# A change to a kernel

A Trainium2 kernel in Tile for eight cores. Each change is traced through the code before it is run; then its result is given, and at the end why.

## The inputs

From the reference program:

~~~python
kernel_name = 'mk_conv_preact_d1_conv_nhwc16_r2_6c1e6b'
_drawn_inputs = setup_float32
def setup_float32(seed: int=0):
    np.random.seed(seed)
    _w = jnp.asarray
    def _rec_inputs():
        import jax
        import jax.numpy as jnp
        _gk = jax.random.key(0)
        x = -0.0002928 + 1 * jax.random.normal(jax.random.fold_in(_gk, 1), (8, 256, 32, 16), jnp.float32)
        return x
    x = _rec_inputs()
    def _L0_conv_setup():
        import jax, jax.numpy as jnp
        import numpy as np
        B, S, C_IN, M = (8, 256, 32, 16)
        C_OUT, N_HEADS = (32, 8)
        C_H = C_OUT * N_HEADS
        def _mv_linear(x, W, b):
            return jnp.einsum('oc,bscm->bsom', W, x) + b[None, None, :, None]
        key = jax.random.key(0)
        ks = jax.random.split(key, 9)
        scale = 0.02
        return {'x': jax.random.normal(ks[0], (B, S, C_IN, M), dtype=jnp.float32), 'Wq': jax.random.normal(ks[1], (C_H, C_IN), dtype=jnp.float32) * scale, 'bq': jnp.zeros((C_H,), dtype=jnp.float32), 'Wk': jax.random.normal(ks[2], (C_H, C_IN), dtype=jnp.float32) * scale, 'bk': jnp.zeros((C_H,), dtype=jnp.float32), 'Wv': jax.random.normal(ks[3], (C_H, C_IN), dtype=jnp.float32) * scale, 'bv': jnp.zeros((C_H,), dtype=jnp.float32), 'Wo': jax.random.normal(ks[4], (C_OUT, C_H), dtype=jnp.float32) * scale, 'bo': jnp.zeros((C_OUT,), dtype=jnp.float32)}
    _L0_conv_all = _L0_conv_setup()
    _L0_conv_in = {k: v for k, v in _L0_conv_all.items() if k in ('Wq', 'bq', 'Wk', 'bk', 'Wv', 'bv', 'Wo', 'bo')}
    del _L0_conv_all
    return {'x': x, 'L0_conv_Wq': _L0_conv_in['Wq'], 'L0_conv_bq': _L0_conv_in['bq'], 'L0_conv_Wk': _L0_conv_in['Wk'], 'L0_conv_bk': _L0_conv_in['bk'], 'L0_conv_Wv': _L0_conv_in['Wv'], 'L0_conv_bv': _L0_conv_in['bv'], 'L0_conv_Wo': _L0_conv_in['Wo'], 'L0_conv_bo': _L0_conv_in['bo']}
def setup_float32(seed=0):
    import zlib
    import numpy as np
    out = dict(_drawn_inputs(seed))
    spreads = {'L0_conv_bq': (0.0, 0.388),
     'L0_conv_bk': (0.0, 0.338),
     'L0_conv_bv': (0.0, 0.1),
     'L0_conv_bo': (0.0, 0.1)}
    factors = {'L0_conv_Wq': 8.0, 'L0_conv_Wk': 3.111}
    for name, (base, spread) in spreads.items():
        noise = np.random.default_rng([zlib.crc32(name.encode()), seed]).standard_normal(out[name].shape)
        drawn = base * np.exp(spread * noise) if base else spread * noise
        out[name] = jnp.asarray(drawn.astype(out[name].dtype))
    for name, factor in factors.items():
        out[name] = (out[name] * factor).astype(out[name].dtype)
    return out
def setup_inputs():
    return {k: jnp.asarray(v).astype(jnp.bfloat16) for k, v in setup_float32(0).items()}
~~~

## The kernel

This version passes the check below.

~~~python
from contextlib import ExitStack
import concourse.bass as bass
import concourse.tile as tile
from concourse import mybir
from concourse.libnrt import PhysicalAddress
from concourse.masks import make_identity
from concourse.replica_groups import get_dma_mask_from_physical, logical_to_physical_core_id
BF = mybir.dt.bfloat16
F32 = mybir.dt.float32
I32 = mybir.dt.int32
ALU = mybir.AluOpType
ACT = mybir.ActivationFunctionType
AX = mybir.AxisListType
ENG = mybir.EngineType
EPS = 1e-5
ORDER = """
sum0 sq0 dupk sum1 sq1 dupq st0s wkt msq0 wqt sq3 cen0 st1s v0 sq2 sum23 gra0 av0 wqT1 msq1 cen1 wkT
v1 stat23 wqT0 gmm0 av1 va23 sq5 gra1 tmm0 vb23.D sq6 vc23.D gmm1 wot tev0.A vd23.P sum47 tmm1 pow23
sq7 qk0a sq4 wotc.D qk0b max0a tev1.A qk1 n2.P max0b stat47 exp0a qk2 n3.D va47 exp0b max1 vb47.P
gram2 qk3 vc47.P gm2 vd47.P exp1 max2 pow47 tm2 xt0 max3 te2.A xe0.D n4.P exp2 qk4 r0.D n5.D qk5
n7.D n6.P max4 exp3 gram4 qk6 gm4 max5 exp4 tm4 r1.P gram6 max6 qk7 exp5 gm6 dupv cs0 te4.D cs1 xt2
exp6 csc0 max7 qk8 wos0.P qk9 xe2.D r2.P exp7 max8 wf0 qk10 wb0 tm6 exp8 open max9 fin0 cs2 r3.D y0
xt4 te6.A max10 cs3 send0 exp9 qk11 csc1 xe4.D qk12 wos1.P max11 exp10 qk13 r4.D max12 rcvx0 wf1 cs4
ilx0.P exp11 xt6 wb1 max13 fin1 qk14 exp12 csc2 r5.D y1 qk15 wos2.P stx0 max14 rcvy0 cs5 exp13 send1
wf2 wos3.D ily0.P wb2 max15 fin2 exp14 wf3 wb3 y2 fin3 r6.D xe6.D send2 exp15 cs6 sty0 y3 rcvx1 ra7
wos4.D rcvy1 csa7 ilx1.D send3 wf4 ily1.A rb7 wb4 stx1 wos5.D csb7 rcvx2 fin4 wf5 wos6.D sty1 y4
il2.A wf6 wb5 send4 wb6 fin5 rcvx3 fin6 y5 st2 y6 send5 il3.D send6 st3 il4.D ilb5.A ila5.D st4
ila6.A ilb6.A sta6 stb6
"""
def input_shard_spec():
    return {"x": (None, None, None, ("core_a", "core_b", "hbm"))}
class CopyOnAct:
    def __init__(self, nc):
        self.tensor_copy = nc.scalar.copy
def kernel(tc, ins, outs):
    nc = tc.nc
    x, out = ins["x"], outs[0]
    Wq, Wk, Wv, Wo = (ins["L0_conv_W" + k] for k in "qkvo")
    bq, bk, bv, bo = (ins["L0_conv_b" + k] for k in "qkvo")
    NB = 8
    groups = [(0, 2, (0, 1)), (2, 4, (0, 1)), (4, 5, (0, 1)), (5, 6, (0, 1)), (6, 7, (0, 1)), (7, 8, (0,)), (7, 8, (1,))]
    lo_of, hi_of, ms_of = zip(*groups)
    group_of = {(b, m): gi for gi, (lo, hi, ms) in enumerate(groups) for b in range(lo, hi) for m in ms}
    width = [(hi - lo) * len(ms) for lo, hi, ms in groups]
    with (
        tc.sbuf_pool(name="const", bufs=1) as cp,
        tc.sbuf_pool(name="work", bufs=2) as wp,
        tc.psum_pool(name="pqk", bufs=4) as pqk,
        tc.psum_pool(name="pg", bufs=1) as ppg,
        tc.psum_pool(name="pt", bufs=1) as ppt,
        tc.psum_pool(name="pc", bufs=2) as ppc,
        tc.manual_schedule(engines={ENG.PE, ENG.Activation, ENG.DVE, ENG.Pool, ENG.SP}),
        ExitStack() as stack,
    ):
        x_sb = cp.tile([128, NB, 2, 64], BF, name="x_sb")
        xv = x.rearrange("b (p s) c m -> p b (s c m)", p=128)
        x_dst = x_sb[:].rearrange("p b s f -> p b (s f)")
        wq_in = cp.tile([128, 2, 32], BF, name="wq_in")
        wk_in = cp.tile([128, 2, 32], BF, name="wk_in")
        wv_in = cp.tile([128, 2, 32], BF, name="wv_in")
        wo_in = cp.tile([32, 256], BF, name="wo_in")
        bv_in = cp.tile([128, 2], BF, name="bv_in")
        bo_own = cp.tile([66, 2, 32], BF, name="bo_own")
        warm = cp.tile([1, 2], F32, name="warm")
        wview = lambda w: w.rearrange("(h p) c -> p h c", h=2)
        rows = lambda v, n: v[None, :].to_broadcast([n, 256])
        nc.vector.memset(warm[:], 0.0)
        wkT = cp.tile([66, 256], BF, name="wkT")
        wqT = cp.tile([66, 2, 256], BF, name="wqT")
        blank = cp.tile([128, 512 * max(width)], BF, name="blank")
        nc.vector.memset(wqT[64:66], 0.0)
        nc.vector.memset(bo_own[:], 0.0)
        nc.scalar.activation(out=warm[:, 1:2], in_=warm[:, 0:1], func=ACT.Exp)
        nc.sync.dma_start(out=x_dst[:, 0:2], in_=xv[:, 0:2])
        nc.sync.dma_start(out=wk_in[:], in_=wview(Wk))
        nc.sync.dma_start(out=wq_in[:], in_=wview(Wq))
        nc.sync.dma_start(out=x_dst[:, 2:4], in_=xv[:, 2:4])
        nc.sync.dma_start(out=wkT[64:66], in_=rows(bk, 2))
        nc.sync.dma_start(out=x_dst[:, 4:8], in_=xv[:, 4:8])
        for m in range(2):
            nc.sync.dma_start(out=wqT[64 + m : 65 + m, m], in_=rows(bq, 1))
        nc.sync.dma_start(out=wv_in[:], in_=wview(Wv))
        nc.sync.dma_start(out=wo_in[:], in_=Wo[:, :])
        nc.sync.dma_start(out=bv_in[:], in_=bv.rearrange("(h p) -> p h", h=2))
        for m in range(2):
            nc.sync.dma_start(out=bo_own[64 + m : 65 + m, m], in_=bo[None, :])
        par = cp.tile([66, 66], I32, name="par")
        nc.gpsimd.iota(par[:], pattern=[[1, 66]], base=0, channel_multiplier=1)
        ident = cp.tile([128, 128], BF, name="ident")
        make_identity(nc, ident[:])
        nc.gpsimd.memset(blank[:].bitcast(F32), 0.0)
        avg = cp.tile([128, 128], F32, name="avg")
        nc.vector.memset(avg[:], 1.0 / 16384.0)
        xc = cp.tile([128, NB, 2, 66], BF, name="xc")
        nc.vector.memset(xc[:, :, :, 64:66], 1.0)
        par2 = cp.tile([66, 66], I32, name="par2")
        nc.vector.tensor_scalar(par2[:], par[:], 1, None, op0=ALU.bitwise_and)
        mask = cp.tile([66, 66], F32, name="mask")
        nc.vector.tensor_scalar(mask[:], par2[:], -1.0, 1.0, op0=ALU.mult, op1=ALU.add)
        mone = cp.tile([128, 4], F32, name="mone")
        nc.vector.memset(mone[:], -1.0)
        mhalf = cp.tile([128, NB], F32, name="mhalf")
        nc.vector.memset(mhalf[:], -0.5)
        avs = [cp.tile([66, 1], F32, name=f"av{b}") for b in range(2)]
        for t in avs:
            nc.vector.memset(t[64:66], 1.0)
        y_all = [cp.tile([128, 8, 64 * w], BF, name=f"y_all{gi}") for gi, w in enumerate(width)]
        for t, w in zip(y_all, width):
            nc.sync.dma_start(out=t[:].rearrange("p r f -> p (r f)"), in_=blank[:, 0 : 512 * w])
        junk = cp.tile([128, NB, 128], BF, name="junk")
        st = cp.tile([128, 2, NB], F32, name="st")
        rstd = cp.tile([128, NB], F32, name="rstd")
        v0s = [cp.tile([128, 1], F32, name=f"v0_{b}") for b in range(2)]
        def squares(b):
            nc.scalar.activation(
                out=junk[:, b], in_=x_sb[:, b].rearrange("p s f -> p (s f)"), func=ACT.Square,
                accum_out=st[:, 1, b : b + 1],
            )
        def row_sums(lo, hi):
            nc.vector.tensor_reduce(
                out=st[:, 0, lo:hi], in_=x_sb[:, lo:hi].rearrange("p b s f -> p b (s f)"), axis=AX.X, op=ALU.add
            )
        def stats_pe(lo, hi):
            ps = ppc.tile([128, 2, hi - lo], F32, name="pc")
            nc.tensor.matmul(ps[:], avg[:], st[:, :, lo:hi], start=True, stop=True)
            return ps
        def dup(w_in, w2):
            for h in range(2):
                nc.gpsimd.tensor_copy(
                    out=w2[:, h, 0:64].rearrange("p (c m) -> p c m", m=2),
                    in_=w_in[:, h].unsqueeze(2).to_broadcast([128, 32, 2]),
                )
        def dup_v():
            for m in range(2):
                nc.gpsimd.tensor_copy(out=wv2[:, :, m, m:64:2], in_=wv_in[:])
                nc.gpsimd.tensor_copy(out=wv2[:, :, m, 64 + m], in_=bv_in[:])
        wk2 = cp.tile([128, 2, 64], BF, name="wk2")
        wq2 = cp.tile([128, 2, 64], BF, name="wq2")
        def weight_T(w2):
            ps = pqk.tile([64, 256], BF, name="qk")
            for h in range(2):
                nc.tensor.transpose(ps[:, h * 128 : (h + 1) * 128], w2[:, h, :], ident[:])
            return ps[:]
        wv2 = cp.tile([128, 2, 2, 66], BF, name="wv2")
        nc.gpsimd.memset(wv2[:], 0.0)
        woT = cp.tile([128, 2, 32], BF, name="woT")
        t_sbs, xcTs, pgs, gms, pts, ptxs, stash = {}, {}, {}, {}, {}, {}, {}
        def centre(b, M):
            nc.vector.tensor_scalar(xc[:, b, :, 0:64], x_sb[:, b], M, None, op0=ALU.subtract)
        def normalize(b, eng):
            eng.tensor_scalar(
                xc[:, b, :, 0:64], x_sb[:, b], ms[:, 0, b : b + 1], rstd[:, b : b + 1],
                op0=ALU.subtract, op1=ALU.mult,
            )
        def gram1(pg, i, b):
            for s in range(2):
                a = xc[:, b, s, :]
                nc.tensor.matmul(pg[:, i], a, a, start=(s == 0), stop=(s == 1))
        def gram(b0):
            pg = ppg.tile([66, 2, 66], F32, name="pg")
            for i in range(2):
                gram1(pg, i, b0 + i)
            pgs[b0] = pg
        def gm_stage(b0):
            gm = wp.tile([66, 2, 66], BF, name="gm")
            nc.vector.tensor_tensor(
                out=gm[:], in0=pgs[b0][:], in1=mask[:].unsqueeze(1).to_broadcast([66, 2, 66]), op=ALU.mult
            )
            gms[b0] = gm
        def tm_stage(b0):
            pts[b0] = ppt.tile([66, 2, 256], F32, name="pt")
            for i in range(2):
                nc.tensor.matmul(pts[b0][:, i], gms[b0][:, i], wkT[:], start=True, stop=True)
        def t_evac(b0, eng):
            pt = pts[b0]
            t_sb = wp.tile([66, 2, 256], BF, name="t_sb", bufs=3)
            eng.tensor_copy(out=t_sb[:], in_=pt[:])
            for i in range(2):
                t_sbs[b0 + i] = t_sb[:, i]
        def xcT_pe(b0):
            ptx = ppg.tile([66, 2, 2, 128], BF, name="pg")
            for i in range(2):
                for s in range(2):
                    nc.tensor.transpose(ptx[:, i, s], xc[:, b0 + i, s, :], ident[:])
            ptxs[b0] = ptx
        def xcT_evac(b0, eng):
            xcT = wp.tile([66, 2, 2, 128], BF, name="xcT", bufs=4)
            if b0 == 0:
                for i in range(2):
                    if eng is nc.vector:
                        eng.tensor_scalar(xcT[:, i], ptxs[0][:, i], avs[i][:], None, op0=ALU.mult)
                    else:
                        nc.scalar.activation(out=xcT[:, i], in_=ptxs[0][:, i], func=ACT.Copy, scale=avs[i][:])
            else:
                eng.tensor_copy(out=xcT[:], in_=ptxs[b0][:])
            for i in range(2):
                xcTs[b0 + i] = xcT[:, i]
        def wo_transpose():
            stash["wot"] = ps = ppc.tile([128, 2, 32], BF, name="pc")
            wo_v = wo_in[:].rearrange("o (h p) -> o h p", h=2)
            for h in range(2):
                nc.tensor.transpose(ps[:, h], wo_v[:, h], ident[0:32, 0:32])
        ms = cp.tile([128, 2, NB], F32, name="ms")
        sq = cp.tile([128, NB], F32, name="sq")
        vv = cp.tile([128, NB], F32, name="vv")
        def var_a(ps, lo, hi):
            nc.vector.tensor_copy(out=ms[:, :, lo:hi], in_=ps[:])
        def var_b(lo, hi, eng):
            eng.tensor_tensor(out=sq[:, lo:hi], in0=ms[:, 0, lo:hi], in1=ms[:, 0, lo:hi], op=ALU.mult)
        def var_c(lo, hi, eng):
            eng.tensor_tensor(out=vv[:, lo:hi], in0=ms[:, 1, lo:hi], in1=sq[:, lo:hi], op=ALU.subtract)
        def var_d(lo, hi, eng):
            eng.tensor_scalar(vv[:, lo:hi], vv[:, lo:hi], 0.0, EPS, op0=ALU.max, op1=ALU.add)
        def rstd_of(lo, hi):
            nc.gpsimd.tensor_tensor(out=rstd[:, lo:hi], in0=vv[:, lo:hi], in1=mhalf[:, lo:hi], op=ALU.pow)
        qks, nms, es, rss = {}, {}, {}, {}
        def qk_stage(u):
            b, m = divmod(u, 2)
            qk = pqk.tile([128, 2, 256], F32, name="qk")
            dst = [qk[:, h] for h in range(2)]
            qks[u] = [(qk, 2), dst]
            for h in range(2):
                nc.tensor.matmul(
                    dst[h], wqT[:, m, h * 128 : (h + 1) * 128], t_sbs[b], start=True, stop=True
                )
        def max_half(u, i):
            qk, w = qks[u][i]
            nm = wp.tile([128, w], F32, name=f"nm{w}", bufs=4)
            nc.vector.tensor_reduce(out=nm[:], in_=qk[:], axis=AX.X, op=ALU.max, negate=True)
            nms.setdefault(u, []).extend(nm[:, i : i + 1] for i in range(w))
        def max_stage(u):
            max_half(u, 0)
        def exp_half(u, h):
            b, m = divmod(u, 2)
            j = 2 * m + h
            if j == 0:
                es[b] = wp.tile([128, 4, 256], BF, name="e", bufs=3)
                rss[b] = wp.tile([128, 4], F32, name="rs", bufs=3)
            nc.scalar.activation(
                out=es[b][:, j], in_=qks[u][-1][h], func=ACT.Exp, bias=nms[u][h],
                accum_out=rss[b][:, j : j + 1],
            )
        def exp_stage(u):
            for h in range(2):
                exp_half(u, h)
        pcs, woss, wbs, rs, cs_sbs = {}, {}, {}, {}, {}
        def r_stage(b, ms=(0, 1), eng=nc.vector):
            n = 2 * len(ms)
            rt = wp.tile([128, n], BF, name=f"r{n}")
            with nc.allow_low_precision("softmax weights feed a bf16 matmul"):
                if eng is nc.vector:
                    eng.reciprocal(out=rt[:], in_=rss[b][:, 2 * ms[0] : 2 * ms[0] + n])
                else:
                    eng.tensor_tensor(out=rt[:], in0=rss[b][:], in1=mone[:], op=ALU.pow)
            for m in ms:
                rs[b, m] = rt[:, 2 * (m - ms[0]) : 2 * (m - ms[0]) + 2]
        def colsum_stage(b, ms=(0, 1)):
            gi = group_of[b, ms[0]]
            if gi not in pcs:
                if ms == (1,):
                    pcs[gi] = pqk.tile([128, 512], F32, name="qk")
                else:
                    pcs[gi] = ppc.tile([128, 512], F32, name="pc")
            cs = pcs[gi][:, 0 : 2 * width[gi]].rearrange("p (b m k) -> p b m k", m=len(ms), k=2)
            for i, m in enumerate(ms):
                for k in range(2):
                    for h in range(2):
                        nc.tensor.matmul(
                            cs[:, b - lo_of[gi], i, k : k + 1], es[b][:, 2 * m + h, k * 128 : (k + 1) * 128],
                            rs[b, m][:, h : h + 1], start=(h == 0), stop=(h == 1),
                        )
        def cs_copy(gi):
            cs_sbs[gi] = wp.tile([128, 2 * width[gi]], F32, name="cs_sb")
            nc.vector.tensor_copy(out=cs_sbs[gi][:], in_=pcs[gi][:, 0 : 2 * width[gi]])
        def wos_stage(gi):
            w = width[gi]
            wos = wp.tile([128, w, 2, 32], BF, name=f"wos{w}")
            eng, cs = nc.vector, pcs[gi][:, 0 : 2 * w]
            if gi in cs_sbs:
                eng, cs = nc.gpsimd, cs_sbs[gi][:]
            eng.tensor_tensor(
                out=wos[:],
                in0=woT[:].unsqueeze(1).to_broadcast([128, w, 2, 32]),
                in1=cs.rearrange("p (a k) -> p a k", k=2).unsqueeze(3).to_broadcast([128, w, 2, 32]),
                op=ALU.mult,
            )
            woss[gi] = wos
        def wf_of(gi):
            return pcs[gi][0:66, 16 : 16 + 32 * width[gi]]
        def wf_stage(gi):
            lo, hi, ms = groups[gi]
            wf = wf_of(gi).rearrange("p (b m o) -> p b m o", b=hi - lo, m=len(ms))
            wos = woss[gi][:].rearrange("p (b m) k o -> p b m k o", m=len(ms))
            for i, m in enumerate(ms):
                for k in range(2):
                    nc.tensor.matmul(wf[:, :, i], wv2[:, k, m, :], wos[:, :, i, k], start=(k == 0), stop=(k == 1))
        def wb_stage(gi):
            lo, hi, ms = groups[gi]
            n, k = hi - lo, len(ms)
            wb = wp.tile([66, n, 32, k], BF, name=f"wb{n * k}")
            wf = wf_of(gi).rearrange("p (b m o) -> p b m o", b=n, m=k)
            wbv = wb[:].rearrange("p b o m -> p b m o")
            bias = bo_own[:, ms[0] : ms[0] + k]
            nc.vector.tensor_tensor(
                out=wbv, in0=wf, in1=bias.unsqueeze(1).to_broadcast([66, n, k, 32]), op=ALU.add
            )
            wbs[gi] = wb
        def fin_of(gi):
            n = hi_of[gi] - lo_of[gi]
            return pcs[gi][:, 144 : 144 + 64 * width[gi]].rearrange("p (b s f) -> p b s f", b=n, s=2)
        def fin_stage(gi):
            fin, wb = fin_of(gi), wbs[gi]
            for i in range(hi_of[gi] - lo_of[gi]):
                for s in range(2):
                    nc.tensor.matmul(
                        fin[:, i, s], xcTs[lo_of[gi] + i][:, s], wb[:, i].rearrange("p o m -> p (o m)"),
                        start=True, stop=True,
                    )
        def y_stage(gi):
            lo, hi, ms = groups[gi]
            n = hi - lo
            xs = x_sb[:, lo:hi]
            if len(ms) == 1:
                xs = xs.rearrange("p b s (c m) -> p b s c m", m=2)[:, :, :, :, ms[0]]
            nc.vector.tensor_tensor(
                out=y_all[gi][:, 0].rearrange("p (b s f) -> p b s f", b=n, s=2), in0=fin_of(gi), in1=xs, op=ALU.add
            )
        def open_exchange():
            nonlocal cc
            cc = stack.enter_context(
                tc.collective(
                    replica_groups=[list(range(8))], shared_outs=[t[:] for t in y_all], sems=len(groups) + n_pairs + 1,
                )
            )
        n_pairs = sum(w == 4 for w in width)
        def pieces(gi):
            if width[gi] < 4:
                return [(gi, 0, 64 * width[gi])]
            return [(gi, 0, 128), (len(groups) + gi, 128, 256)]
        def receive(arm, dst, sem, acquire):
            others = [
                logical_to_physical_core_id(arm.logical + k, arm.node_id_4, trn_type="TRN2") for k in range(1, 8)
            ]
            inc = sum(get_dma_mask_from_physical(p, dst).bit_count() for p in others)
            cc.wait_inc(sem, inc, acquire=[acquire])
        def receive_piece(gi, i):
            for arm in tc.SwitchCoreId([ENG.Pool], n=512):
                if arm.logical % 8 == 0:
                    dst = logical_to_physical_core_id(arm.logical, arm.node_id_4, trn_type="TRN2")
                    sem, f0, f1 = pieces(gi)[i]
                    receive(arm, dst, cc.sems[sem], y_all[gi][:, :, f0:f1])
        def send(gi):
            for arm in tc.SwitchCoreId([ENG.Pool], n=512):
                r = arm.logical % 8
                dst = logical_to_physical_core_id(arm.logical - r, arm.node_id_4, trn_type="TRN2")
                if r == 0:
                    if gi == 0:
                        cc.wait_entry_barrier(synchronizes=[t[:] for t in y_all])
                    if gi >= len(groups) - 3:
                        receive(arm, dst, cc.sems[gi], y_all[gi][:])
                else:
                    to = PhysicalAddress.from_phys(dst)
                    mask_to_dst = get_dma_mask_from_physical(arm.pa.phys, dst)
                    for sem, f0, f1 in pieces(gi):
                        cc.remote_dma(
                            y_all[gi][:, r, f0:f1], y_all[gi][:, 0, f0:f1], remote_sem=cc.sems[sem], pid=to.pnc,
                            routing_id=to.rid, dma_engine_mask=mask_to_dst, local_sem=cc.sems[-1],
                        )
                    if gi == len(groups) - 1:
                        cc.wait_inc(
                            cc.sems[-1], (len(groups) + n_pairs) * mask_to_dst.bit_count(),
                            acquire_for_writing=[t[:] for t in y_all], block_collective=True,
                        )
        cc = None
        yos = {}
        parts = {"": (0, 2), "x": (0, 2), "y": (2, 4), "a": (0, 1), "b": (1, 2)}
        def interleave(gi, eng, part):
            lo, hi, ms = groups[gi]
            q0, q1 = parts[part]
            n = 2 * (hi - lo)
            if ms != (1,):
                yos[gi, part] = cp.tile([128, q1 - q0, 32, 8, 2], BF, name=f"yo{gi}{part}")
            yo = yos[group_of[lo, 0], part]
            if len(ms) == 1:
                src = y_all[gi][:].rearrange("p r (q c) -> p q c r", q=n)
                dst = yo[:, :, :, :, ms[0]]
            else:
                src = y_all[gi][:].bitcast(F32).rearrange("p r (q c) -> p q c r", q=n)
                dst = yo[:].rearrange("p q c r m -> p q (c r m)").bitcast(F32).rearrange(
                    "p q (c r) -> p q c r", r=8
                )
            def copy():
                for q in range(q0, q1):
                    eng.tensor_copy(out=dst[:, q - q0], in_=src[:, q])
            engine = {id(nc.gpsimd): ENG.Pool, id(nc.vector): ENG.DVE}.get(id(eng), ENG.Activation)
            for arm in tc.SwitchCoreId([engine], n=512):
                if arm.logical % 8 == 0:
                    copy()
        def store(gi, part):
            yo = yos[group_of[lo_of[gi], 0], part]
            q0, q1 = parts[part]
            b = lo_of[gi] + q0 // 2
            for arm in tc.SwitchCoreId([ENG.SP], n=512):
                if arm.logical % 8 == 0:
                    if q1 - q0 == 2:
                        nc.sync.dma_start(
                            out=out[b].rearrange("(p s) c m -> p (s c m)", p=128),
                            in_=yo[:].rearrange("p s c r m -> p (s c r m)"),
                        )
                    else:
                        nc.sync.dma_start(
                            out=out[b].rearrange("(p s) c m -> s p (c m)", s=2)[q0],
                            in_=yo[:].rearrange("p s c r m -> p (s c r m)"),
                        )
        def msq_stage(b):
            stash["msq", b] = msq = cp.tile([128, 1], F32, name=f"msq{b}")
            mean = stash["st", b][:, 0, 0:1]
            nc.vector.tensor_scalar(msq[:], mean, mean, EPS, op0=ALU.mult, op1=ALU.subtract)
        def v_stage(b):
            nc.vector.tensor_scalar(
                v0s[b][:], stash["st", b][:, 1, 0:1], stash["msq", b][:], EPS, op0=ALU.subtract, op1=ALU.max
            )
        def av_stage(b):
            nc.gpsimd.tensor_tensor(
                out=avs[b][0:64], in0=v0s[b][0:64], in1=mhalf[0:64, 0:1], op=ALU.pow
            )
        def gram_first(b):
            stash["pg", b] = pg = ppg.tile([66, 1, 66], F32, name="pg")
            gram1(pg, 0, b)
        def gm_first(b):
            stash["gm", b] = gm = cp.tile([66, 66], BF, name=f"gm0_{b}")
            nc.vector.scalar_tensor_tensor(
                out=gm[:], in0=stash["pg", b][:, 0], scalar=avs[b][:], in1=mask[:], op0=ALU.mult, op1=ALU.mult
            )
        def tm_first(b):
            stash["pt", b] = pt = (ppc if b else ppt).tile([66, 256], F32, name="pc" if b else "pt")
            nc.tensor.matmul(pt[:], stash["gm", b][:], wkT[:], start=True, stop=True)
        def t_first(b, e):
            t0 = cp.tile([66, 256], BF, name=f"t0_{b}")
            if e == "A":
                nc.scalar.activation(out=t0[:], in_=stash["pt", b][:], func=ACT.Copy, scale=avs[b][:])
            else:
                nc.vector.tensor_scalar(t0[:], stash["pt", b][:], avs[b][:], None, op0=ALU.mult)
            t_sbs[b] = t0[:]
        def wq_evac(m):
            nc.scalar.activation(out=wqT[0:64, m], in_=stash["wqt"], func=ACT.Copy, scale=mask[0:64, m : m + 1])
        def qk_half(h):
            half = pqk.tile([128, 1, 256], F32, name="qk")
            qks.setdefault(0, [[]])[-1].append(half[:, 0])
            qks[0].insert(-1, (half, 1))
            nc.tensor.matmul(
                half[:, 0], wqT[:, 0, h * 128 : (h + 1) * 128], t_sbs[0], start=True, stop=True
            )
        copiers = {"A": CopyOnAct(nc), "P": nc.gpsimd, "D": nc.vector}
        on_engine = {}
        todo = dict(
            sum23=lambda: row_sums(2, 4), sum47=lambda: row_sums(4, 8), pow23=lambda: rstd_of(2, 4),
            dupk=lambda: dup(wk_in, wk2), dupq=lambda: dup(wq_in, wq2),
            wkt=lambda: stash.update(wkt=weight_T(wk2)), wqt=lambda: stash.update(wqt=weight_T(wq2)),
            wkT=lambda: nc.scalar.copy(out=wkT[0:64], in_=stash["wkt"]),
            qk0a=lambda: qk_half(0), qk0b=lambda: qk_half(1),
            exp0a=lambda: exp_half(0, 0), exp0b=lambda: exp_half(0, 1),
        )
        for b in range(2):
            todo[f"sum{b}"] = lambda b=b: row_sums(b, b + 1)
            todo[f"st{b}s"] = lambda b=b: stash.update({("st", b): stats_pe(b, b + 1)})
        for lo, hi in ((2, 4), (4, 8)):
            q = f"{lo}{hi - 1}"
            todo["stat" + q] = lambda lo=lo, hi=hi: stash.update({("ms", lo): stats_pe(lo, hi)})
            todo["va" + q] = lambda lo=lo, hi=hi: var_a(stash["ms", lo], lo, hi)
            for name, f in zip("bcd", (var_b, var_c, var_d)):
                on_engine[f"v{name}{q}"] = lambda e, f=f, lo=lo, hi=hi: f(lo, hi, copiers[e])
        for m, letter in enumerate("ab"):
            todo[f"r{letter}7"] = lambda m=m: r_stage(7, (m,))
            todo[f"cs{letter}7"] = lambda m=m: colsum_stage(7, (m,))
        todo["max0a"] = lambda: max_half(0, 0)
        todo["max0b"] = lambda: max_half(0, 1)
        todo["dupv"] = dup_v
        todo["wot"] = wo_transpose
        on_engine["wotc"] = lambda e: copiers[e].tensor_copy(out=woT[:], in_=stash["wot"][:])
        todo["open"] = open_exchange
        todo["pow47"] = lambda: rstd_of(4, 8)
        by_number = dict(
            max=max_stage, exp=exp_stage, qk=qk_stage, gram=gram, gm=gm_stage, tm=tm_stage, xt=xcT_pe,
            cs=colsum_stage, csc=cs_copy, wf=wf_stage, wb=wb_stage, fin=fin_stage,
            y=y_stage, send=send, rcvx=lambda gi: receive_piece(gi, 0), rcvy=lambda gi: receive_piece(gi, 1), sq=squares, msq=msq_stage, v=v_stage, av=av_stage, gra=gram_first,
            gmm=gm_first, tmm=tm_first, wqT=wq_evac, cen=lambda b: centre(b, stash["st", b][:, 0, 0:1]),
        )
        on_engine.update(
            tev=t_first,
            te=lambda b, e: t_evac(b, copiers[e]),
            r=lambda b, e: r_stage(b, eng=copiers[e]),
            wos=lambda gi, e: wos_stage(gi),
            n=lambda b, e: normalize(b, nc.gpsimd if e == "P" else nc.vector),
            xe=lambda b, e: xcT_evac(b, CopyOnAct(nc) if e == "A" else nc.vector),
        )
        for part in parts:
            on_engine["il" + part] = lambda gi, e, part=part: interleave(gi, copiers[e], part)
            by_number["st" + part] = lambda gi, part=part: store(gi, part)
        for word in ORDER.split():
            name, _, e = word.partition(".")
            stage = name.rstrip("0123456789")
            if name in todo:
                todo[name]()
            elif name in on_engine:
                on_engine[name](e)
            elif e:
                on_engine[stage](int(name[len(stage) :]), e)
            else:
                by_number[stage](int(name[len(stage) :]))
~~~

## The check

Each version is built for the chip and then run in the instruction-level simulator with its race detector on. The run must end, and the outputs must be finite and agree with the reference within bounds. A version can fail by a data race, a semaphore race, a deadlock, NaN or inf, wrong values, a read of memory that it has not written, or a refusal by the build. The simulator fills memory that was never written with NaN and refuses most reads of bytes that still belong to an earlier tile. Tile gives a tile its slot at its first write; tiles of one tag take their slots in the order in which the code first writes them, while other ready work may be reordered; a deadlock over slots is found when the kernel is built.

## Change 1, to the kernel above

~~~diff
--- before.py
+++ after.py
@@ -14,18 +14,18 @@
 ENG = mybir.EngineType
 EPS = 1e-5
 ORDER = """
-sum0 sq0 dupk sum1 sq1 dupq st0s wkt msq0 wqt sq3 cen0 st1s v0 sq2 sum23 gra0 av0 wqT1 msq1 cen1 wkT
-v1 stat23 wqT0 gmm0 av1 va23 sq5 gra1 tmm0 vb23.D sq6 vc23.D gmm1 wot tev0.A vd23.P sum47 tmm1 pow23
-sq7 qk0a sq4 wotc.D qk0b max0a tev1.A qk1 n2.P max0b stat47 exp0a qk2 n3.D va47 exp0b max1 vb47.P
-gram2 qk3 vc47.P gm2 vd47.P exp1 max2 pow47 tm2 xt0 max3 te2.A xe0.D n4.P exp2 qk4 r0.D n5.D qk5
-n7.D n6.P max4 exp3 gram4 qk6 gm4 max5 exp4 tm4 r1.P gram6 max6 qk7 exp5 gm6 dupv cs0 te4.D cs1 xt2
-exp6 csc0 max7 qk8 wos0.P qk9 xe2.D r2.P exp7 max8 wf0 qk10 wb0 tm6 exp8 open max9 fin0 cs2 r3.D y0
-xt4 te6.A max10 cs3 send0 exp9 qk11 csc1 xe4.D qk12 wos1.P max11 exp10 qk13 r4.D max12 rcvx0 wf1 cs4
-ilx0.P exp11 xt6 wb1 max13 fin1 qk14 exp12 csc2 r5.D y1 qk15 wos2.P stx0 max14 rcvy0 cs5 exp13 send1
-wf2 wos3.D ily0.P wb2 max15 fin2 exp14 wf3 wb3 y2 fin3 r6.D xe6.D send2 exp15 cs6 sty0 y3 rcvx1 ra7
-wos4.D rcvy1 csa7 ilx1.D send3 wf4 ily1.A rb7 wb4 stx1 wos5.D csb7 rcvx2 fin4 wf5 wos6.D sty1 y4
-il2.A wf6 wb5 send4 wb6 fin5 rcvx3 fin6 y5 st2 y6 send5 il3.D send6 st3 il4.D ilb5.A ila5.D st4
-ila6.A ilb6.A sta6 stb6
+sum0 sq0 dupk sum1 sq1 dupq st0s st1s msq0 sq2 wqt cen0 v0 wkt sq3 sum23 gra0 av0 wqT1 msq1 cen1 wkT
+v1 stat23 sq6 gmm0 av1 wqT0 va23 gra1 tmm0 vb23.D sq7 vc23.D gmm1 wot tev0.A vd23.P sum47 tmm1 pow23
+sq4 qk0a sq5 wotc.D qk0b max0a tev1.A qk1 n2.P max0b stat47 exp0a qk2 n3.D va47 exp0b max1 vb47.P
+gram2 qk3 vc47.P gm2 vd47.P exp1 max2 pow47 tm2 xt0 max3 te2.A xe0.D n6.P exp2 qk4 n4.D r0.D qk5
+n5.D n7.P max4 exp3 gram4 qk6 gm4 max5 cs0 exp4 gram6 r1.P tm4 max6 qk7 exp5 gm6 dupv te4.D cs1 xt2
+exp6 csc0 max7 qk8 wos0.P tm6 xe2.D r2.P exp7 max8 wf0 qk9 wb0 qk10 te6.A open r3.D max9 cs2 exp8
+fin0 cs3 max10 xt4 exp9 csc1 qk11 y0 wos1.P xe4.D qk12 max11 send0 exp10 wf1 r4.D wb1 cs4 max12
+exp11 fin1 qk13 y1 rcvx0 qk14 wos2.D exp12 ilx0.P r5.D max13 wf2 cs5 qk15 wos3.D exp13 wb2 max14
+fin2 rcvy0 wf3 stx0 xt6 send1 send2 wb3 ily0.A y2 rcvx1 r6.D max15 rcvy1 cs6 ilx1.P exp14 fin3 sty0
+ily1.D wos4.D sty1 exp15 y3 wf4 ra7 xe6.D rcvx2 csa7 stx1 send3 wb4 il2.A fin4 rb7 wos5.D y4 csb7
+wf5 rcvx3 wos6.D send4 wb5 st2 wf6 il3.D send5 fin5 send6 wb6 y5 st3 fin6 il4.D y6 ila5.D ilb5.A st4
+ila6.D ilb6.A sta6 stb6
 """
 def input_shard_spec():
     return {"x": (None, None, None, ("core_a", "core_b", "hbm"))}
~~~

### Trace

1. The diff has one hunk, and it changes only `ORDER`. No stage body, pool, tag, shape or semaphore count changes.
 - Lines 1-3: `st1s`, `wqt`, `wkt`, the `sq` words and `wqT0` move. Tags `qk` (4 slots) and `pc` (2), and tile `st`, are involved.
 - Lines 4-6: `n4` to `n7`, `cs0`, `gram6`, `tm4`, `tm6`, `te6`, `open` and `exp8` move. Tags `pg` (1), `pt` (1), `gm` (2) and `r4` (2) are involved.
 - Lines 7-9: `csc2` vanishes, `wos2` moves from P to D, and `xt6`, `send1`, `send2` and `y2` move.
 - Lines 10-12: the tails change: `send3` to `send6`, `y3` to `y6`, and the interleaves and stores.

2. The method: `manual_schedule` names all five engines, so each engine follows the order of the words. If every producer and every slot release of a word stands earlier in `ORDER`, no cycle can form. Each place is tested against that.

3. Tag `pc`: first writes run st0s, st1s, stat23, wot, tmm1, stat47, cs0, cs2, cs4, cs5, cs6, csa7.
 - stat23 takes st0s's slot. Its readers msq0, cen0 and v0 all stand before it.
 - wot takes st1s's slot, whose last reader is v1, which is earlier. tmm1 follows va23, and stat47 follows wotc.
 - cs0 follows tev1, and cs2 follows va47. cs4 needs group 0 done, and y0 is earlier. cs5 needs y1, which is earlier.
 - cs6 needs group 2 done, and y2 stands just ahead (`ily0.A y2 rcvx1 r6.D max15 rcvy1 cs6`). csa7 needs y3, which is earlier.
 The tag has no cycle.

4. qk1 takes wkt's slot after wkT. qk2 takes wqt's slot; wqT1 and wqT0 both stand before it. From qk5, qk(u) needs exp(u-4):
 - qk5 after exp1, qk8 after exp4, and qk10 after exp6 (`exp6 csc0 max7 qk8`, then qk9, qk10).
 - qk12 after exp8, qk14 after exp10, qk15 after exp11.
 - csb7 needs exp12, which is earlier.
 Data also precedes: qk8 follows te4, and qk12 follows te6. This closes.

5. Tags `pg` and `pt`: the `pg` order is gra0, gra1, gram2, xt0, gram4, gram6, xt2, xt4, xt6. The evacuations between them are gmm0, gmm1, gm2, xe0, gm4, gm6, xe2 and xe4, each ahead of the next first write. For `pt`, tm4 follows te2 and tm6 follows te4. gm6 takes gm2's slot, which tm2 released. All stand earlier.

6. Could the early `cs0` or the late `exp8` disturb tag `e` (3 slots)? es[3] at exp6 needs cs0, es[4] at exp8 needs cs1, es[5] at exp10 needs cs2, es[6] at exp12 needs cs3. All are earlier. es[7] at exp14 needs cs4, also earlier. The `rs` tiles follow r0 to r4 likewise.

7. `csc2` is gone: does `wos2.D` read a missing copy? `wos_stage` tests `if gi in cs_sbs`, which is false for 2, so it takes `eng, cs = nc.vector, pcs[gi][:, 0 : 2 * w]`. That is VectorE with one PSUM input (`cs`) and one SBUF input (`woT`), within the limit of one PSUM tensor input that the Trainium skill's PSUM page states. The operand is legal.

8. Accumulation bits: cs, wf and fin share a bank, and `start=True` clears bits for the whole bank by quadrant. Each start/stop pair is issued back to back inside one stage, so no open group loses its bits. Data is not cleared.

9. Now the sends against the y stages. `send` reads `y_all[gi][:, 0, f0:f1]`; `y_stage` writes `y_all[gi][:, 0]`. The only earlier writer of `y_all[gi]` is the fill from `blank`, which is zeros.
 - gi=0: `y0` on line 7, `send0` later on that line. Good.
 - gi=1: `y1` on line 8, `send1` on line 9. Good.
 - gi=2: line 9 reads `send1 send2 wb3 ily0.A y2`. `send2` precedes `y2`.
 - gi=3: `y3`, then `send3`. gi=4: `y4`, then `send4`. Good.
 - gi=5 and 6: `il3.D send5 fin5 send6 wb6 y5 st3 fin6 il4.D y6`. Both sends precede their y stages.
 In the old order, y2, y5 and y6 each stood before their send.

10. Can the dependency tracking repair this? Dependencies follow the traced order. The read in `send5` is traced before the write in `y5`, so the fill from `blank` is the write that it depends on. No name or wait ties `send5` to a later `y5`.

11. Follow groups 5 and 6 on ranks 1 to 7. `send6`, with gi == len(groups)-1, does `cc.wait_inc(cc.sems[-1], ... acquire_for_writing=[t[:] for t in y_all])`. The count is (7 + 2) times the mask bits: group 0 two pieces, group 1 two, groups 2 to 6 one each, so 9 sends. All 9 were issued, so the wait ends. y5 and y6 are traced after this acquire, so their writes follow the completed reads. The payload of sends 5 and 6 is therefore the zeros.

12. On rank 0, `send5` and `send6` wait only for the arrivals, which do come. There is no hang. `ila5`, `ilb5`, `ila6` and `ilb6` then interleave slots 1 to 7 of `y_all[5]` and `y_all[6]`, which hold zeros. `out[7]` receives rank 0's own channels correctly (y5 and y6 precede the interleaves) and zeros for the other seven ranks. The reference has x plus the attention output there, of order 1.

13. Group 2 has a second side: `y2` on VectorE writes `y_all[2]` after `send2` has started reading it, and the `local_sem` wait stands only in `send6`. Whether a wait for the read's completion is generated for y2 is not printed. If none is, that is an unordered read and write of the same bytes; if one is, rank 0 gets zeros for batch 4 as well.

14. Remaining places: ila5 creates the `a` tile before ila6 fills it, and ilb5 precedes ilb6. The stores follow their interleaves. `open` still precedes y0 and send0.

15. Weighing: slots, banks and operands close. The certain fault is that sends 5 and 6 ship blank zeros, giving finite wrong values for batch 7. The possible earlier one is a race between `send2`'s read and `y2`, which rests on an unprinted wait. The forecast is wrong values, with a data race as the main alternative.

Verdict before the run: it gives wrong values (chance of passing: 3 in 100).

### Result

The version failed with a data race.

~~~text
concourse.bass_interp.WorkerRaceCondition: Worker process crashed during simulation: 2 (exit code 1), 3 (exit code 1), 5 (exit code 1), 6 (exit code 1), 7 (exit code 1)
Worker 2 raised bass_rust.RaceCondition: Single-core race (core 1)
WRITE(y_all2_168) without proper synchronization with prior op READ(y_all2_168) that updates collective_9_88 to 80, but this WRITE only waited on collective_9_88 >= 0. The prior op reads the source of core 1's remote-DMA group 5: 0 of 1 directions arrived. The prior op is SDMA packets on hostgen queue block 1 (after this core's REBASE #1) engines 0,1,2,3,4,5,6,7,8,9,10,11,12,13,14,15 (#5 on engine 0).
Prior Instruction I-2765 :  PL RemoteDMAHostgenTriggerAnt wait:S[monotonic_255]>=R[Pool_monotonic_255_cnt] out=[dt.bfloat16@y_all2_168_set+128:[[1024, 128], [1, 128]]] in=[dt.bfloat16@y_all2_168_set:[[1024, 128], [1, 128]]] local_sem_update=SyncUpdate(sync_type='semaphore', id=110, ant_name='collective_9_88', update_mode='sem-add-imm', update_value=16, update_reg=None) dma_engine_masks=[65535] alu_ops=[0] n_srcs=[1] n_dsts=[1] dst_core_ids=[4] dst_routing_ids=[0] dst_write_sems=[103] dst_write_sem_names=['collective_2_88'] src_core_ids=[256] src_read_sems=[256] src_read_sem_names=['']  layer=t [cut]
Current Instruction I-3341 : DVE TensorTensor wait:S[DMAHW7_88]>=32 out=[dt.bfloat16@y_all2_168_set:[[1024, 128], [1, 128]]] in=[dt.float32@pc_1469_set+144:[[512, 128], [1, 128]], dt.bfloat16@x_sb_114_set+512:[[1024, 128], [1, 128]]] op=AluOpType.add  update:S[DVE_88]++1 layer=timed_kernel
Prior Instruction Traceback:
File "kernel.py", line 510, in kernel
by_number[stage](int(name[len(stage) :]))
File "kernel.py", line 365, in send
cc.remote_dma(
~~~

## Trying a fix

Steps 9 and 13 found it: I-2765 is `send2`, the fifth send (5 x 16 = 80 on `collective_9_88`), and I-3341 is `y2`, waiting only for >= 0. Each send needs its `y` first, so `send2`, `send5` and `send6` move behind `y2`, `y5` and `y6`.

~~~diff
--- before.py
+++ after.py
@@ -23,7 +23,7 @@
 fin0 cs3 max10 xt4 exp9 csc1 qk11 y0 wos1.P xe4.D qk12 max11 send0 exp10 wf1 r4.D wb1 cs4 max12
 exp11 fin1 qk13 y1 rcvx0 qk14 wos2.D exp12 ilx0.P r5.D max13 wf2 cs5 qk15 wos3.D exp13 wb2 max14
-fin2 rcvy0 wf3 stx0 xt6 send1 send2 wb3 ily0.A y2 rcvx1 r6.D max15 rcvy1 cs6 ilx1.P exp14 fin3 sty0
+fin2 rcvy0 wf3 stx0 xt6 send1 wb3 ily0.A y2 send2 rcvx1 r6.D max15 rcvy1 cs6 ilx1.P exp14 fin3 sty0
 ily1.D wos4.D sty1 exp15 y3 wf4 ra7 xe6.D rcvx2 csa7 stx1 send3 wb4 il2.A fin4 rb7 wos5.D y4 csb7
-wf5 rcvx3 wos6.D send4 wb5 st2 wf6 il3.D send5 fin5 send6 wb6 y5 st3 fin6 il4.D y6 ila5.D ilb5.A st4
+wf5 rcvx3 wos6.D send4 wb5 st2 wf6 il3.D fin5 wb6 y5 send5 st3 fin6 il4.D y6 send6 ila5.D ilb5.A st4
 ila6.D ilb6.A sta6 stb6
 """
~~~

Each send now reads slot 0 after its `y` has written it, and on rank 0 `send5` and `send6` still announce their arrivals before `ila5`, `ilb5`, `ila6` and `ilb6`. The order of the sends, the nine local increments and every PSUM slot order stay as they were. Nothing that `y5` or `y6` needs follows a send, so no cycle appears. The remaining risk is a second fault elsewhere in the new `ORDER`; a recount of slots and receives shows none. Chance of passing: 91 in 100.

The patched version passed the check.

The pass confirms the two edited lines together, though no run tested either alone and no chip ran them. It cures the fault: each send carries a written sum. Given up are the early places of `send2`, `send5` and `send6`. The forecast's "Nothing that `y5` or `y6` needs follows a send" is false of the order: `fin6` stands after `send5`; it does not wait for that send.

## Why change 1 failed

By default `cc.wait_inc` only declares a gain. With `acquire_for_writing`, of this core's accesses to the named buffers only the later writes wait for it, and the one such acquire on `cc.sems[-1]` is in `send6`. Before the change each `y` stood ahead of its send, so Tile ordered the send behind the write.

A chip could be harmed (not run). The Trainium skill's DMA page makes the full completion count the sign that a DMA is done, and this write awaited none of the send's count. Rank 0 could receive the `blank` zeros or a mixture.

The trace in hindsight. Step 13 left open whether a wait is generated for `y2`. The rule on `cc.wait_inc` closes it: a declaration cannot bind a write traced before it. Its statement that `y2` writes after `send2` has started reading is false: nothing orders the write after that start either. Step 15 ranked the race below wrong values, but it stops the simulation before any output is compared.

Steps 10 and 11 hold: nothing makes `send5` wait for a later `y5`, while `y5` and `y6` are traced after `send6`'s acquire of every `y_all`. Their writes follow the reads, and sends 5 and 6 carry only zeros. That second fault is real by the code, but no run reached it; the patched version removes it too.

Step 12's claim that rank 0's sends wait for arrivals is false. Those `wait_inc` calls hold no engine; later accesses to the acquired buffers wait.

To carry over. When a reorder moves a remote send ahead of the write of its source, find the acquire that names the source and counts the send on its local semaphore, and check that it is traced before that write. For a send with `local_sem=`: if it is not, expect a race first; if it is, expect stale data.
